# A change to a kernel

A Trainium2 kernel in Tile. Each change is traced through the code before it is run; then its result is given, and at the end why.

## The inputs

From the reference program:

~~~python
kernel_name = 'mk_gnn_ffn_d4_gnn_r8_5af5a5'
~~~

The reference program's inputs, by name, type and shape:

~~~text
x: float32 [1250, 512]
src: int32 [20000]
dst: int32 [20000]
edge_attr_4: float32 [20000, 4]
L0_gnn_W: float32 [512, 512]
L0_gnn_b: float32 [512]
L0_ffn_gate_w: float32 [8, 512]
L0_ffn_gate_b: float32 [8]
L0_ffn_w1: float32 [8, 512, 2048]
L0_ffn_b1: float32 [8, 2048]
L0_ffn_w2: float32 [8, 2048, 512]
L0_ffn_b2: float32 [8, 512]
L1_gnn_W: float32 [512, 512]
L1_gnn_W_edge: float32 [4, 512]
L1_gnn_att_src: float32 [4, 128]
L1_gnn_att_dst: float32 [4, 128]
L1_gnn_att_edge: float32 [4, 128]
L1_gnn_bias: float32 [512]
L1_gnn_gamma: float32 [512]
L1_gnn_beta: float32 [512]
L1_ffn_Wr: float32 [512, 8]
L1_ffn_br: float32 [8]
L1_ffn_W1: float32 [8, 512, 256]
L1_ffn_b1: float32 [8, 256]
L1_ffn_W2: float32 [8, 256, 512]
L1_ffn_b2: float32 [8, 512]
L2_gnn_W1: float32 [512, 1024]
L2_gnn_att_src1: float32 [4, 256]
L2_gnn_att_dst1: float32 [4, 256]
L2_gnn_b1: float32 [1024]
L2_gnn_W2: float32 [1024, 1024]
L2_gnn_att_src2: float32 [4, 256]
L2_gnn_att_dst2: float32 [4, 256]
L2_gnn_b2: float32 [1024]
L2_gnn_fcW: float32 [1024, 512]
L2_gnn_fcb: float32 [512]
L2_ffn_gfc1_w: float32 [512, 512]
L2_ffn_gfc1_b: float32 [512]
L2_ffn_gfc2_w: float32 [8, 512]
L2_ffn_gfc2_b: float32 [8]
L2_ffn_W1: float32 [256, 512]
L2_ffn_b1: float32 [256]
L2_ffn_W2: float32 [512, 256]
L2_ffn_b2: float32 [512]
L2_ffn_ln_g: float32 [512]
L2_ffn_ln_b: float32 [512]
L2_ffn_tv_W1: float32 [8, 256, 512]
L2_ffn_tv_b1: float32 [8, 256]
L2_ffn_tv_W2: float32 [8, 512, 256]
L2_ffn_tv_b2: float32 [8, 512]
L2_ffn_tv_ln_g: float32 [8, 512]
L2_ffn_tv_ln_b: float32 [8, 512]
L3_gnn_W_self: float32 [512, 512]
L3_gnn_W_neigh: float32 [512, 512]
L3_gnn_bias: float32 [512]
L3_gnn_gamma: float32 [512]
L3_gnn_beta: float32 [512]
L3_ffn_W_router: float32 [512, 32]
L3_ffn_b_router: float32 [32]
L3_ffn_W_up: float32 [8, 512, 1365]
L3_ffn_b_up: float32 [8, 1365]
L3_ffn_W_down: float32 [32, 1365, 512]
L3_ffn_b_down: float32 [32, 512]
~~~

## The kernel

This version passes the check below. Parts that the changes do not touch are left out, as marked.

~~~python
from contextlib import ExitStack
from types import SimpleNamespace
import concourse.bass as bass
import concourse.tile as tile
from concourse import mybir
from concourse._compat import with_exitstack
from concourse.masks import make_identity
F32 = mybir.dt.float32
F16 = mybir.dt.float16
BF16 = mybir.dt.bfloat16
I32 = mybir.dt.int32
U32 = mybir.dt.uint32
U16 = mybir.dt.uint16
AF = mybir.ActivationFunctionType
OP = mybir.AluOpType
AX = mybir.AxisListType
ds = bass.ds
N = 1250
E = 20000
D = 512
P = 125
NT = N // P
EJ = E // P
GS = 512
NG = 50
NM = 46
# ... lines 27 to 31 left out
class Net:
    def __init__(self, ctx, tc, a):
# ... lines 34 to 37 left out
        self.stream("wst")
# ... lines 39 to 54 left out
        self.bgrp = c.tile([1, NG], I32, name="bgrp")
        self.wa = [c.tile([128, kt, 8], F32, name=f"wa{j}") for j, kt in ((1, 4), (2, 8))]
        self.mbd = tc.dram_tile([N, N], BF16, name="mbd")
    def pool(self, ctx, name, bufs=1, side=None):
        return ctx.enter_context(self.tc.tile_pool(name=name, bufs=bufs, side=side, reuse_waits="tile"))
    def stream(self, name):
        self.wctx = ExitStack()
        self.wst = self.pool(self.wctx, name, bufs=4)
    def bank(self, name):
        return self.psum.tile([128, 512], F32, name=name, tag="b")
    def weights(self, src, p, n, name, queue=None):
        w = self.wst.tile([128, 2048], F32, name=name, tag="w")
        dst = w[:p, :n]
        if len(src.shape) == 3:
            dst = dst.rearrange("p (k n) -> p k n", k=src.shape[1])
        (queue or self.nc.sync).dma_start(dst, src)
        return dst
# ... lines 72 to 129 left out
    def l0_gnn(self, done):
        nc, tc, a, X, ES, SI = self.nc, self.tc, self.a, self.X, self.ES, self.SI
        W1 = N + 1
        with ExitStack() as ctx:
# ... lines 134 to 139 left out
            with ExitStack() as c2:
                table, rowi = self.grouped(c2)
                w = self.wst.tile([128, 2048], F32, name="g0w", tag="w").rearrange("p (k n) -> p k n", k=4)
                held = [self.wst.tile([128, 2048], F32, name="held", tag="w") for _ in range(3)]
                def records(g):
                    o = nc.sync.value_load(rowi[0:1, g:g + 1], min_val=0, max_val=E)
                    nc.sync.dma_start(ES[:, 4 * g:4 * g + 4, :].rearrange("p t r -> p (t r)"),
                                      table[ds(o, GS), :].rearrange("(p t) r -> p (t r)", p=128))
                for g in range(18):
                    records(g)
                r = self.pool(c2, "ring")
# ... lines 151 to 178 left out
                def counted(g):
# ... lines 180 to 184 left out
                    b = nc.scalar.value_load(self.bgrp[0:1, g:g + 1], min_val=0, max_val=NT - 1)
                    for i, (c0, cn) in enumerate(cols):
                        nc.scalar.copy(S[:, ds(b, 1), c0:c0 + cn], pss[i][:P, None, :cn])
# ... lines 188 to 226 left out
                ET = mybir.EngineType
                with self.rest([ET.PE, ET.DVE, ET.Activation]):
# ... lines 229 to 231 left out
            with ExitStack() as c2:
                r = self.pool(c2, "g0r", bufs=2)
                one = self.pool(c2, "g0d")
# ... lines 235 to 307 left out
    def topk(self, p, wm, ne, k, rows, name, dup=False):
# ... lines 309 to 313 left out
        with ExitStack() as c2:
            q = self.pool(c2, name + "_t")
# ... lines 316 to 329 left out
        idx = p.tile([rows, nr, ne], I32, name=name + "_idx")
# ... lines 331 to 351 left out
        nc, tc, a, X, ne = self.nc, self.tc, self.a, self.X, 8
# ... lines 353 to 374 left out
    def l0_ffn(self, route, nxt):
        nc, tc, a, X = self.nc, self.tc, self.a, self.X
        ne, cap, hid = 8, 187, 2048
        nf = hid // 128
        rows = [(0, 128), (128, cap - 128)]
        xnd, xd = self.f0.xnd, self.f0.xd
        with ExitStack() as ctx:
# ... lines 382 to 392 left out
            for t in range(NT):
                nc.vector.tensor_scalar(nv[:, t, 0:1], self.iota_p[:P, :], float(t * P), None, OP.add)
            spare = p.tile([128, 2], F32, name="f0spare")
            for r in range(2):
                nc.vector.tensor_scalar(spare[:, r:r + 1], self.iota_p, float(N + 128 * r), None, OP.add)
            with ExitStack() as c2:
                pr = self.softmax(c2, self.f0, ne, "f0r")
                q = self.pool(c2, "f0q")
# ... lines 401 to 424 left out
            gi = p.tile([128, ne, 2], I32, name="f0gi")
            si = p.tile([128, ne, 2], I32, name="f0si")
# ... lines 427 to 451 left out
            def turned(e):
                xgt[e] = q.tile([128, 4, cap], F32, name="f0xgt")
                for k in range(4):
                    ps = self.bank("f0_ps")
                    for r, (r0, rn) in enumerate(rows):
                        nc.tensor.transpose(ps[:, r0:r0 + rn], xgs[e][r][:rn, k * 128:(k + 1) * 128],
                                            self.ident[:rn, :rn])
                    self.copy(xgt[e][:, k, :], ps[:, :cap])
            def up(e, c):
                if c == 0:
                    ht[e] = q.tile([128, nf, cap], F32, name="f0ht")
                w = self.weights(a["L0_ffn_w1"][e, c], 128, 2048, "f0w1").rearrange("p (k n) -> p k n", k=4)
                for f in range(4):
                    ps = self.bank("f0_ps1")
                    for k in range(4):
                        nc.tensor.matmul(ps[:, :cap], lhsT=w[:, k, f * 128:(f + 1) * 128],
                                         rhs=xgt[e][:, k, :], start=k == 0, stop=k == 3)
                    ft = 4 * c + f
                    nc.scalar.activation(ht[e][:, ft, :], ps[:, :cap], AF.Gelu, bias=b1[:, e, ft:ft + 1])
            def down(e):
                acc[e] = [self.bank(f"f0_acc{d}") for d in range(4)]
                for c in range(4):
                    w = self.weights(a["L0_ffn_w2"][e, c], 128, 2048, "f0w2").rearrange("p (f n) -> p f n", f=4)
                    for f in range(4):
                        for d in range(4):
                            nc.tensor.matmul(acc[e][d][:, :cap], lhsT=w[:, f, d * 128:(d + 1) * 128],
                                             rhs=ht[e][:, 4 * c + f, :], start=c == 0 and f == 0, stop=c == 3 and f == 3)
# ... lines 479 to 505 left out
            turned(0)
            for e in range(ne):
                up(e, 0)
# ... lines 509 to 513 left out
                for c in range(1, 4):
                    up(e, c)
                if e + 1 < ne:
                    turned(e + 1)
                prepare(e)
                down(e)
# ... lines 520 to 532 left out
    def l1_start(self, ctx):
# ... lines 534 to 543 left out
        f.ctx = ExitStack()
# ... lines 545 to 558 left out
        def prepare(e):
            if e == 1:
                wt = self.weights(a["L1_gnn_WT"].rearrange("p h k -> p (h k)"), 128, 2048, "g1wt")
# ... lines 562 to 577 left out
                nc.vector.tensor_scalar(em[:, 0, :], ps[:, 48:52], 1.0 / E, None, OP.mult)
# ... lines 579 to 584 left out
        def later(i, xt):
            if i == 0:
                f.w = self.weights(a["L1_gnn_W"].rearrange("(k p) n -> p k n", p=128), 128, 2048, "g1w")
# ... lines 588 to 610 left out
    def l1_gnn(self, nxt):
# ... lines 612 to 616 left out
        with ExitStack() as c2:
            self.l1_edges(c2)
        self.stream("wst2")
        done = self.l1_route(nxt)
        with ExitStack() as c2:
            q = self.pool(c2, "g1f")
            q2 = self.pool(c2, "g1f2", bufs=2)
            bb = self.rowbc(q, a["L1_gnn_bias"], D, "g1b")
            gam = q.tile([128, 4], F32, name="g1gam")
            nc.gpsimd.dma_start(gam, a["L1_gnn_gamma"])
            den = q.tile([P, NT, nh], F32, name="g1den")
            nc.vector.tensor_scalar(den, ACC[:, :, :, ch], 1e-16, None, OP.add)
            nc.vector.reciprocal(den, den)
            ps = self.bank("g1_ps3")
            for h in range(nh):
                for i in range(NT):
                    nc.tensor.matmul(ps[:, h * ch:(h + 1) * ch], lhsT=den[:, i, h:h + 1].to_broadcast([P, 128]),
                                     rhs=ACC[:, i, h, 0:ch], start=i == 0, stop=i == NT - 1)
            O = self.f1.norm.xn
            for i in range(NT):
                ov = O[:, i, :].rearrange("p (h c) -> p h c", h=nh)
                if i % 3:
                    nc.vector.tensor_tensor(ov, ACC[:, i, :, 0:ch], den[:, i, :, None].to_broadcast([P, nh, ch]), OP.mult)
                else:
                    for h in range(nh):
                        nc.scalar.activation(ov[:, h], ACC[:, i, h, 0:ch], AF.Copy, scale=den[:, i, h:h + 1])
            mu = q.tile([128, D], F32, name="g1mu")
            nc.vector.scalar_tensor_tensor(mu, ps, 1.0 / N, bb, OP.mult, OP.add)
            nc.vector.tensor_tensor(mu, bb, mu, OP.subtract)
            ps = self.bank("g1_ps4")
            for i in range(NT):
                nc.vector.tensor_tensor(O[:, i, :], O[:, i, :], mu[:P, :], OP.add)
                sq = q2.tile([P, D], F32, name="g1sq")
                nc.scalar.activation(sq, O[:, i, :], AF.Square)
                nc.tensor.matmul(ps, lhsT=self.ones[:P, :], rhs=sq, start=i == 0, stop=i == NT - 1)
            row = q.tile([1, D], F32, name="g1row")
            nc.vector.tensor_copy(row, ps[0:1, :])
            ps = self.bank("g1_ps6")
            for b in range(4):
                nc.tensor.matmul(ps[:, b:b + 1], lhsT=row[:, b * 128:(b + 1) * 128], rhs=self.ones[0:1, 0:1],
                                 start=True, stop=True)
            var = q.tile([128, 4], F32, name="g1var")
            nc.vector.tensor_scalar(var, ps[:, 0:4], 1.0 / N, EPS, OP.mult, OP.add)
            rs = q.tile([128, 4], F32, name="g1rs")
            self.rsqrt(q, rs, var, "g1")
            nc.vector.tensor_tensor(rs, rs, gam, OP.mult)
            dg = q.tile([128, 4, 128], F32, name="g1dg")
            nc.vector.tensor_tensor(dg, self.ident[:, None, :].to_broadcast([128, 4, 128]),
                                    rs[:, :, None].to_broadcast([128, 4, 128]), OP.mult)
            ps = self.bank("g1_ps5")
            nc.tensor.matmul(ps, lhsT=self.ones, rhs=dg.rearrange("p b n -> p (b n)"), start=True, stop=True)
            for i in range(NT):
                nc.vector.tensor_tensor(O[:, i, :], O[:, i, :], ps[:P, :], OP.mult)
                nc.vector.tensor_tensor(X[:, i, :], X[:, i, :], O[:, i, :], OP.add)
                done(i)
    def l1_route(self, ctx):
        nc, a, X, ne = self.nc, self.a, self.X, 8
        f = self.f1 = SimpleNamespace()
        p = f.p = self.pool(ctx, "f1")
        f.xnd = self.tc.dram_tile([N, D], F32, name="f1xn")
        f.norm = Norm(self, ctx, "f1n", keep="rows", scalar=True)
        f.wr = p.tile([128, 4, ne], F32, name="f1wr")
        nc.gpsimd.dma_start(f.wr, a["L1_ffn_Wr"].rearrange("(k p) e -> p k e", p=128))
        f.br = self.rowbc(p, a["L1_ffn_br"], ne, "f1br")
        f.logits = {}
        def later(i, xt):
            if not f.logits:
                f.logits[0] = self.bank("f1_ps")
            for k in range(4):
                nc.tensor.matmul(f.logits[0][:P, i * ne:(i + 1) * ne], lhsT=xt[:, k, :],
                                 rhs=f.wr[:, k, :], start=k == 0, stop=k == 3)
        xts = {}
        def done(i):
            if not f.norm.pair(i, X):
                return
            for j in (i - 1, i):
                nc.gpsimd.dma_start(f.xnd[j * P:(j + 1) * P, :], f.norm.xn[:, j, :])
                xts[j] = f.norm.turned(j)
            for j in (i - 3, i - 2):
                if j >= 0:
                    later(j, xts.pop(j))
            if i == NT - 1:
                for j in (i - 1, i):
                    later(j, xts.pop(j))
# ... lines 701 to 707 stand in the diff
            q = self.pool(ctx, "f1q", bufs=2)
            w4 = self.pool(ctx, "f1w", bufs=4)
            nid = p.tile([P, NT], F32, name="f1nid")
            for t in range(NT):
                nc.vector.tensor_scalar(nid[:, t:t + 1], self.iota_p[:P, :], float(t * P), None, OP.add)
            lt = p.tile([128, 128], F32, name="f1lt")
            nc.vector.tensor_scalar(lt, self.iota[:, :128], self.iota_p, None, OP.is_gt)
            fl = p.tile([P, ne, NT], F32, name="f1fl")
            nc.vector.memset(fl, 1.0)
            nc.vector.memset(fl[:, :, 0:1], 0.0)
            lg = p.tile([P, NT, ne], F32, name="f1lg")
            nc.vector.tensor_tensor(lg, self.f1.logits[0][:P, :NT * ne].rearrange("p (t e) -> p t e", t=NT),
                                    self.f1.br[:P, None, :].to_broadcast([P, NT, ne]), OP.add)
            m8 = p.tile([P, NT, 8], F32, name="f1m8")
            i8 = p.tile([P, NT, 8], U32, name="f1i8")
            for i in range(NT):
                nc.vector.max(m8[:, i, :], lg[:, i, :])
                nc.vector.max_index(i8[:, i, :], m8[:, i, :], lg[:, i, :])
            i1 = p.tile([P, NT], F32, name="f1i1")
            nc.vector.tensor_copy(i1, i8[:, :, 0])
            mk = p.tile([P, ne, NT], F32, name="f1mk")
            nc.vector.tensor_tensor(mk, i1[:, None, :].to_broadcast([P, ne, NT]),
                                    self.iota[:P, :ne, None].to_broadcast([P, ne, NT]), OP.is_equal)
            mkf = mk.rearrange("p e t -> p (e t)")
            ps = self.bank("f1_ps0")
            nc.tensor.matmul(ps[:P, :ne * NT], lhsT=lt[:P, :P], rhs=mkf, start=True, stop=True)
            ps2 = self.bank("f1_ps1")
            nc.tensor.matmul(ps2[:P, :ne * NT], lhsT=self.ones[:P, :P], rhs=mkf, start=True, stop=True)
            tot = p.tile([P, ne, NT], F32, name="f1tot")
            nc.vector.tensor_copy(tot.rearrange("p e t -> p (e t)"), ps2[:P, :ne * NT])
            inc = p.tile([P, ne, NT], F32, name="f1inc")
            nc.vector.tensor_tensor_scan(inc.rearrange("p e t -> p (e t)"), fl.rearrange("p e t -> p (e t)"),
                                         tot.rearrange("p e t -> p (e t)"), 0.0, OP.mult, OP.add)
            n1 = p.tile([P, ne], F32, name="f1n1")
            nc.vector.tensor_scalar(n1, inc[:, :, NT - 1], 127.0, None, OP.add)
            ni = p.tile([P, ne], I32, name="f1ni")
            nc.vector.tensor_copy(ni, n1)
            gi = p.tile([P, ne], I32, name="f1gi")
            nc.vector.tensor_scalar(gi, ni, 7, None, OP.logical_shift_right)
            gn = p.tile([P, ne], F32, name="f1gn")
# ... lines 748 to 753 stand in the diff
            es = p.tile([1, ng], F32, name="f1es")
            nc.vector.tensor_reduce(es, eg, AX.X, OP.add)
            nc.vector.tensor_scalar(es, es, float(ne - 1), None, OP.min)
            ei = p.tile([1, ng], I32, name="f1ei")
            nc.vector.tensor_copy(ei, es)
            nc.vector.tensor_tensor(gend, gend, gn, OP.subtract)
            nc.vector.tensor_tensor(inc, inc, tot, OP.subtract)
            nc.vector.scalar_tensor_tensor(inc, gend[:, :, None].to_broadcast([P, ne, NT]), 128.0, inc,
                                           OP.mult, OP.add)
            nc.vector.tensor_tensor(inc.rearrange("p e t -> p (e t)"), inc.rearrange("p e t -> p (e t)"),
                                    ps[:P, :ne * NT], OP.add)
            nc.vector.tensor_tensor(inc, inc, mk, OP.mult)
            pos = p.tile([P, NT], F32, name="f1pos")
            nc.vector.tensor_reduce(pos, inc.rearrange("p e t -> p t e"), AX.X, OP.add)
            posi = p.tile([P, NT], I32, name="f1posi")
            nc.vector.tensor_copy(posi, pos)
            qi = p.tile([P, 2, NT], I32, name="f1qi")
            nc.vector.tensor_scalar(qi[:, 0], posi, 127, None, OP.bitwise_and)
            nc.vector.tensor_scalar(qi[:, 1], posi, 7, None, OP.logical_shift_right)
            qf = p.tile([P, 2, NT], F32, name="f1qf")
            nc.vector.tensor_copy(qf, qi)
            sl = p.tile([P, NT, 128], F16, name="f1sl")
            nc.vector.tensor_tensor(sl, self.iota[:P, None, :128].to_broadcast([P, NT, 128]),
                                    qf[:, 0, :, None].to_broadcast([P, NT, 128]), OP.is_equal)
            gr = p.tile([P, NT, ng], F32, name="f1gr")
            nc.vector.tensor_tensor(gr, self.iota[:P, None, :ng].to_broadcast([P, NT, ng]),
                                    qf[:, 1, :, None].to_broadcast([P, NT, ng]), OP.is_equal)
            gn16 = p.tile([P, NT, ng], F16, name="f1gn16")
            nc.vector.tensor_tensor(gn16, gr, nid[:, :, None].to_broadcast([P, NT, ng]), OP.mult)
            ps = self.bank("f1_ps5")
            for t in range(NT):
                nc.tensor.matmul(ps[:, :ng], lhsT=sl[:, t, :], rhs=gn16[:, t, :], start=t == 0, stop=t == NT - 1)
            node = p.tile([128, ng], I32, name="f1node")
            nc.vector.tensor_copy(node, ps[:, :ng])
            xg, xt, w, b, h = {}, {}, {}, {}, {}
            def fetched(g):
                xg[g] = w4.tile([128, D], F32, name="f1xg")
                self.gather(xg[g], xnd, node[:, g:g + 1])
                r = nc.sync.value_load(ei[0:1, g:g + 1], min_val=0, max_val=ne - 1)
                w[g] = self.weights(a["L1_ffn_w"][ds(r, 1), :, :].rearrange("o p n -> (o p) n"), 128, 4 * hid + 2 * D, "f1w")
                b[g] = w4.tile([128, D + 2], F32, name="f1b")
                nc.sync.dma_start(b[g], a["L1_ffn_b"][ds(r, 1), :, :].rearrange("o p n -> (o p) n"))
            def turned(g):
                ps = self.bank("f1_ps2")
                for k in range(4):
                    nc.tensor.transpose(ps[:, k * 128:(k + 1) * 128], xg[g][:, k * 128:(k + 1) * 128], self.ident)
                xt[g] = q.tile([128, 4, 128], F32, name="f1xt")
                self.copy(xt[g].rearrange("p k n -> p (k n)"), ps)
            def up(g):
                w1 = w[g][:, :4 * hid].rearrange("p (k n) -> p k n", k=4)
                ps = self.bank("f1_ps3")
                for f in range(2):
                    for k in range(4):
                        nc.tensor.matmul(ps[:, f * 128:(f + 1) * 128], lhsT=w1[:, k, f * 128:(f + 1) * 128],
                                         rhs=xt[g][:, k, :], start=k == 0, stop=k == 3)
                h[g] = q.tile([128, 2, 128], F32, name="f1h")
                for f in range(2):
                    nc.scalar.activation(h[g][:, f, :], ps[:, f * 128:(f + 1) * 128], AF.Relu,
                                         bias=b[g][:, D + f:D + f + 1])
            def down(g):
                w2 = w[g][:, 4 * hid:4 * hid + 2 * D].rearrange("p (k n) -> p k n", k=2)
                ps = self.bank("f1_ps4")
                for f in range(2):
                    nc.tensor.matmul(ps, lhsT=h[g][:, f, :], rhs=w2[:, f, :], start=f == 0, stop=f == 1)
                y = q.tile([128, D], F32, name="f1y")
                nc.vector.tensor_tensor(y, ps, b[g][:, :D], OP.add)
# ... lines 820 to 831 stand in the diff
            for i in range(NT):
                o = q2.tile([P, D], F32, name="f1og")
                self.gather(o, ys, posi[:, i:i + 1])
                nc.vector.tensor_tensor(X[:, i, :], X[:, i, :], o, OP.add)
                done(i)
    def row_to_dram(self, pool, dst, src, n, name):
        row = pool.tile([8, N], F32, name=name, tag="row")[:n, :]
        for c0, cn in CHUNKS:
            ps = self.bank(name + "_ps")
            for i in range(cn // P):
                self.nc.tensor.transpose(ps[:n, i * P:(i + 1) * P], src[:, c0 // P + i, :], self.ident[:P, :P])
            self.copy(row[:, c0:c0 + cn], ps[:n, :cn])
        self.nc.gpsimd.dma_start(dst, row)
    def gat(self, HT, H, kt, wa, W, bias, name):
        nc, tc = self.nc, self.tc
        nh = 4
        thirds = [(0, 417), (417, 417), (834, 416)]
        asd = tc.dram_tile([2 * nh, N], F32, name=name + "_as")
        qd = tc.dram_tile([2 * nh, N], F32, name=name + "_qd")
        dd = tc.dram_tile([2 * nh, N], F32, name=name + "_dd")
        with ExitStack() as ctx:
            p = self.pool(ctx, name)
            bc = p.tile([128, 2 * nh], F32, name=name + "_b")
            nc.gpsimd.dma_start(bc, bias)
            AC = p.tile([P, NT, 2 * nh], F32, name=name + "_ac")
            A8 = p.tile([P, NT, nh], F32, name=name + "_a8")
            A2 = p.tile([P, NT, nh], F32, name=name + "_a2")
            Q = p.tile([P, NT, nh, 2], F32, name=name + "_q")
            mx = p.tile([P, NT, nh], F32, name=name + "_mx")
            tiny = p.tile([128, 1], F32, name=name + "_tiny")
            nc.vector.memset(tiny, 1e-16)
            rows = self.wst.tile([128, 2048], F32, name=name + "_rows", tag="w")[:2 * nh, :N]
            qm = self.pool(ctx, name + "m", bufs=3)
            qt = self.pool(ctx, name + "t", bufs=7)
            def wide(rows, what):
                return qt.tile([rows, N], F32, name=name + what, tag="t")
            pss = [self.bank(f"{name}_ps{c}") for c in range(3)]
            for k in range(kt):
                for c, (c0, cn) in enumerate(thirds):
                    nc.tensor.matmul(pss[c][:2 * nh, :cn], lhsT=wa[:, k, :], rhs=HT[:, k, c0:c0 + cn],
                                     start=k == 0, stop=k == kt - 1)
            for c, (c0, cn) in enumerate(thirds):
                nc.scalar.copy(rows[:, c0:c0 + cn], pss[c][:2 * nh, :cn])
            nc.sync.dma_start(asd, rows)
            asb = []
            for h in range(nh):
                t = wide(128, "_asb")
                nc.sync.dma_start(t, asd[h:h + 1, :].to_broadcast([128, N]))
                asb.append(t[:P, :])
            ps = self.bank(name + "_ps4")
            for i in range(NT):
                nc.tensor.transpose(ps[:P, i * 8:i * 8 + 8], rows[:, i * P:(i + 1) * P], self.ident[:8, :8])
            nc.vector.tensor_copy(AC, ps[:P, :NT * 8].rearrange("p (t e) -> p t e", t=NT))
            nc.vector.tensor_scalar(A8, AC[:, :, 0:nh], 0.8, None, OP.mult)
            nc.vector.tensor_scalar(A2, AC[:, :, 0:nh], 0.2, None, OP.mult)
            ws = [[self.weights(W[hf, g], 128, 2048, name + "w").rearrange("p (k n) -> p k n", k=4)
                   for g in range(kt // 4)] for hf in range(2)]
            def maxima(h0, tiles=range(NT)):
                if h0 not in junks:
                    junks[h0] = wide(P, "_junk")
                junk = junks[h0]
                for i in tiles:
                    mb = qm.tile([P, N], BF16, name=name + "_mb")
                    nc.gpsimd.dma_start(mb, self.mbd[i * P:(i + 1) * P, :])
                    for h in (h0, h0 + 1):
                        nc.vector.tensor_tensor_reduce(junk, mb, asb[h], 1.0, -3e38, OP.add, OP.max,
                                                       accum_out=mx[:, i, h:h + 1])
                if tiles[-1] < NT - 1:
                    return
                m, d, q = mx[:, :, h0:h0 + 2], AC[:, :, nh + h0:nh + h0 + 2], Q[:, :, h0:h0 + 2, :]
                nc.vector.tensor_tensor(m, m, d, OP.add)
                nc.vector.scalar_tensor_tensor(m, m, 0.2, m, OP.mult, OP.max)
                nc.vector.tensor_tensor(q[:, :, :, 0], d, m, OP.subtract)
                nc.vector.scalar_tensor_tensor(q[:, :, :, 1], d, 0.2, m, OP.mult, OP.subtract)
            junks = {}
            def turned(h0):
                q = Q[:, :, h0:h0 + 2, :]
                qr = wide(4, "_qr")
                for c0, cn in CHUNKS:
                    ps = self.bank(name + "_ps5")
                    for i in range(cn // P):
                        nc.tensor.transpose(ps[:4, i * P:(i + 1) * P],
                                            q[:, c0 // P + i].rearrange("p h j -> p (h j)"), self.ident[:P, :P])
                    nc.scalar.copy(qr[:, c0:c0 + cn], ps[:4, :cn])
                nc.sync.dma_start(qd[2 * h0:2 * h0 + 4, :], qr)
# ... lines 917 to 924 left out
            def terms(h):
                qb[h] = []
                for j in range(2):
                    t = self.wst.tile([128, 2048], F32, name=name + "_qb", tag="w")[:, :N]
# ... lines 929 to 933 left out
            turned(0)
# ... lines 935 to 1017 left out
            for n, (h, s) in enumerate(steps):
                if late and n < 5:
                    maxima(2, range(2 * n, 2 * n + 2))
                if n == 5:
                    turned(2)
# ... lines 1023 to 1037 left out
    def l2_norm(self, ctx):
# ... lines 1039 to 1042 left out
        f.ctx = ExitStack()
        nm = Norm(self, f.ctx, "g2n", side="right", scalar=True)
        def done(i):
            if nm.pair(i, X):
                for j in (i - 1, i):
                    nm.turned(j, f.HT[:, 0:4, j * P:(j + 1) * P])
        return done
    def l2_gnn(self, ctx, nxt):
        nc, a, X, HT = self.nc, self.a, self.X, self.g2.HT
        self.g2.ctx.close()
        with ctx:
            with ExitStack() as c2:
                q = self.pool(c2, "g2h")
# ... lines 1056 to 1059 left out
            with ExitStack() as c2:
                q = self.pool(c2, "g2f", side="right")
# ... lines 1062 to 1065 left out
                ws = [self.weights(fw[c], 128, 2048, "g2fw") for c in range(2)]
# ... lines 1067 to 1081 left out
    def l2_start(self, ctx):
        nc, a, ne = self.nc, self.a, 8
# ... lines 1084 to 1102 left out
        for r, nm in ((0, "b"), (32, "g")):
            base = self.rowbc(p, a["L2_ffn_ln_" + nm], D, "f2ln" + nm)
            nc.gpsimd.dma_start(tv[r:r + 8, :], a["L2_ffn_tv_ln_" + nm])
            f.ln[nm] = base, tv, r
    def merged_norm(self, nm):
        nc = self.nc
        base, tv, r = self.f2.ln[nm]
# ... lines 1110 to 1115 left out
    def l2_ffn(self, start):
        nc, a, X, f2 = self.nc, self.a, self.X, self.f2
        ne, hid = 8, 256
        gb1, g2w, g2b, g2c, b1, tb1, tb2, p = f2.gb1, f2.g2w, f2.g2b, f2.g2c, f2.b1, f2.tb1, f2.tb2, f2.p
        XN, XNT = f2.norm.xn, f2.norm.xnt
        with ExitStack() as ctx:
            for i in range(NT):
                f2.norm.turned(i)
            w = self.weights(a["L2_ffn_gfc1_w"].rearrange("(k p) n -> p k n", p=128), 128, 2048, "f2gw")
# ... lines 1125 to 1152 left out
            c2 = ExitStack()
            t2 = self.pool(c2, "f2t", bufs=4, side="right")
            for nm, kt in (("W1", 4), ("W2", 2)):
                m[nm] = p.tile([128, 4 * hid], F32, name="f2m" + nm).rearrange("p (k n) -> p k n", k=kt)
                nc.sync.dma_start(m[nm], a["L2_ffn_" + nm].rearrange("(k p) n -> p k n", p=128))
                tv = a["L2_ffn_tv_" + nm].rearrange("e (k p) n -> e p k n", p=128)
                for e in range(0, ne, 2):
                    t = (self.wst if nm == "W1" else t2).tile([128, 2, kt, 4 * hid // kt], F32, name="f2tv", tag="w")
                    for j in range(2):
                        nc.sync.dma_start(t[:, j], tv[e + j])
                        tvs[nm, e + j] = t[:, j]
            def merged(nm, c0, c1):
                o = m[nm][:, :, c0:c1]
                for e in range(ne):
                    nc.vector.scalar_tensor_tensor(o, tvs[nm, e][:, :, c0:c1], g[:, e:e + 1], o, OP.mult, OP.add)
            h = p.tile([128, 2, N], F32, name="f2h")
            def up(f):
                for c0, cn in CHUNKS:
                    ps = self.bank("f2_ps4")
                    for k in range(4):
                        nc.tensor.matmul(ps[:, :cn], lhsT=m["W1"][:, k, f * 128:(f + 1) * 128],
                                         rhs=XNT[:, k, c0:c0 + cn], start=k == 0, stop=k == 3)
                    nc.scalar.activation(h[:, f, c0:c0 + cn], ps[:, :cn], AF.Relu, bias=b1[:, f:f + 1])
# ... lines 1176 to 1178 left out
            up(0)
            merged("W1", 128, 256)
            up(1)
# ... lines 1182 to 1188 left out
            c2.close()
            done = start()
            nm = Norm(self, ctx, "f2l", bufs=2)
            for i in range(NT):
# ... lines 1193 to 1198 left out
                self.add_normed(nm, i, XN[:, i, :], lng)
                done(i)
    def add_normed(self, nm, i, h, gamma):
        nc, X = self.nc, self.X
        o = nm.tile(i, h, o=h)
        nc.vector.tensor_tensor(o, o, gamma[:P, :], OP.mult)
        nc.vector.tensor_tensor(X[:, i, :], X[:, i, :], o, OP.add)
    def l3_start(self, ctx):
# ... lines 1207 to 1210 left out
        wn = self.weights(a["L3_gnn_W_neigh"].rearrange("(k p) n -> p k n", p=128), 128, 2048, "g3wn")
        ws = self.weights(a["L3_gnn_W_self"].rearrange("(k p) n -> p k n", p=128), 128, 2048, "g3ws")
# ... lines 1213 to 1235 left out
    def l3_gnn(self, done):
        nc, X, f = self.nc, self.X, self.g3
        with ExitStack() as ctx:
            q = self.pool(ctx, "g3q", bufs=2)
            nm = Norm(self, ctx, "g3l", bufs=2)
            for i in range(NT):
# ... lines 1242 to 1248 left out
                self.add_normed(nm, i, h, f.gam)
                done(i)
    def l3_route(self, ctx, out):
        nc, tc, a, X, ne = self.nc, self.tc, self.a, self.X, 32
# ... lines 1253 to 1273 left out
    def l3_ffn(self, out, route):
        nc, tc, a, X = self.nc, self.tc, self.a, self.X
        ne, gs, k, ff = 32, 4, 39, 1365
# ... lines 1277 to 1280 left out
        with ExitStack() as ctx:
# ... lines 1282 to 1285 left out
            with ExitStack() as c2:
                pr = self.softmax(c2, self.f3, ne, "f3r")
# ... lines 1288 to 1290 left out
            ng = ne // gs
# ... lines 1292 to 1306 left out
            def up(g, c):
                if c == 0:
                    ht[g] = q.tile([128, nf, gs * k], F32, name="f3ht")
                    nc.gpsimd.memset(ht[g][64:96, nf - 1, :], 1.0)
                f0 = 4 * c
                cn = min(512, ff - f0 * 128)
                w = self.weights(a["L3_ffn_W_up"][g, :, 4 * f0 * 128:4 * (f0 * 128 + cn)], 128, 4 * cn, "f3wu")
                w = w.rearrange("p (k n) -> p k n", k=4)
                for f in range(f0, min(f0 + 4, nf)):
                    ps = self.bank("f3_ps1")
                    o = (f - f0) * 128
                    for i in range(4):
                        nc.tensor.matmul(ps[:fr[f], :gs * k], lhsT=w[:, i, o:o + fr[f]], rhs=xgt[g][:, i, :],
                                         start=i == 0, stop=i == 3)
                    nc.scalar.activation(ht[g][:fr[f], f, :], ps[:fr[f], :gs * k], AF.Silu,
                                         bias=bu[:fr[f], g, f:f + 1])
            def down(g, ph):
                j0 = ph // 2 * 2
                f0, f1 = halves[ph % 2]
                if ph % 2 == 0:
                    acc[g, j0] = self.bank("f3_ps2")
                ps = acc[g, j0]
                ws = []
                for j in range(j0, j0 + 2):
                    e = g * gs + j
                    w = wdp.tile([128, 6, D], F32, name="f3wd")
                    full = min(f1, nf - 1) - f0
                    nc.sync.dma_start(w[:, :full, :].rearrange("p f n -> p (f n)"),
                                      a["L3_ffn_W_down"][e, :, f0 * D:(f0 + full) * D])
                    if f1 == nf:
                        nc.sync.dma_start(w[:96, full, :], a["L3_ffn_W_down_last"][e])
                    ws.append(w)
                for f in range(f0, f1):
                    n = 128 if f < nf - 1 else 96
                    for h in range(2):
                        j = j0 + h
                        nc.tensor.matmul(ps[64 * h:64 * h + k, :], lhsT=ht[g][:n, f, j * k:(j + 1) * k],
                                         rhs=ws[h][:n, f - f0, :], start=f == 0, stop=f == nf - 1)
                if ph % 2:
                    for h in range(2):
                        e = g * gs + j0 + h
                        y = q.tile([k, D], F32, name=f"f3y{h}")
                        nc.vector.tensor_scalar(y, ps[64 * h:64 * h + k, :], sel[64 * h:64 * h + k, 0, e:e + 1], None,
                                                OP.mult)
                        self.scatter_add(out, idx[:k, 0, e:e + 1], y)
            gathered(0)
            for c in range(3):
                up(0, c)
            gathered(1)
            for g in range(ng):
                for ph in range(4):
                    down(g, ph)
                    if ph < 3 and g + 1 < ng:
                        up(g + 1, ph)
                    if ph == 1 and g + 2 < ng:
                        gathered(g + 2)
    def edge_bits(self):
# ... lines 1364 to 1369 left out
        with ExitStack() as c3:
            r = self.pool(c3, "g1b")
            d0 = r.tile([128, ST], F32, name="g1d0")
            nc.vector.tensor_scalar(d0, ES[:, :, 1], float(2 ** nb - 1), None, OP.min)
            x = r.tile([128, ST], I32, name="g1x0")
            nc.vector.tensor_copy(x, d0)
            xp = r.tile([128, 1], I32, name="g1xp0")
# ... lines 1377 to 1379 left out
            nc.vector.memset(T[:, :, 2 * nb:nr], -float(nb) * C)
# ... lines 1381 to 1386 left out
            xs = [x, r.tile([128, ST], I32, name="g1x1")]
            for b in range(nb):
# ... lines 1389 to 1392 left out
                yp = r.tile([128, 1], I32, name=f"g1yp{b}")
# ... lines 1394 to 1405 left out
    def l1_edges(self, ctx):
# ... lines 1407 to 1420 left out
        def gathers(g, after=False):
            G = gq.tile([128, 4, tw], F32, name="G")
            ix, o = SI, 4 * g
            if after:
                ix, o = q8.tile([128, 4], I32, name="ix"), 0
# ... lines 1426 to 1452 left out
        def turned(g):
            for k in range(4):
                nc.tensor.transpose(tr[:P, k * 128:(k + 1) * 128], st[g]["oh"][:, k, :], self.ident)
            ohT = st[g]["ohT"] = q4.tile([P, GS], F32, name="ohT")
            nc.scalar.copy(ohT, tr[:P, :])
# ... lines 1458 to 1461 left out
        def maxima(g):
# ... lines 1463 to 1468 left out
            b = v["b"] = nc.vector.value_load(self.bgrp[0:1, g:g + 1], min_val=0, max_val=NT - 1)
            M = AM[:, ds(b, 1), nh:]
            nc.vector.tensor_tensor(gm, gm, AM[:, ds(b, 1), 0:nh], OP.add)
# ... lines 1472 to 1475 left out
            nc.vector.tensor_copy(mn, AM[:, ds(b, 1), :])
# ... lines 1477 to 1480 left out
        def fetched(g):
            for k in range(4):
                nc.tensor.matmul(mg[:, g % 2 * 4 + k, :], lhsT=st[g]["ohT"][:, k * 128:(k + 1) * 128],
                                 rhs=st[g]["mn"][:, 0, :], start=True, stop=True)
# ... lines 1485 to 1510 left out
        def added(g):
            b, co = st.pop(g)["b"], pr[g // 2]["co"][:, g % 2, :]
            for h in range(nh):
                dst = ACC[:, ds(b, 1), h, :]
# ... lines 1515 to 1524 left out
        E = mybir.EngineType
        with self.tc.manual_schedule(engines={E.DVE, E.Activation, E.PE}):
            for j in range(2):
                gathers(j)
            for i in range(-2, NP + 1):
# ... lines 1530 to 1542 left out
                one(turned, i + 1, 0)
# ... lines 1544 to 1559 left out
                one(turned, i + 1, 1)
                at(coded, i + 2)
                for j in range(2):
                    one(fetched, i + 1, j)
# ... lines 1564 to 1568 left out
        with self.rest([E.PE, E.DVE, E.Activation, E.Pool]):
            for i in range(NP, NG // 2):
# ... lines 1571 to 1575 left out
                for g in (2 * i, 2 * i + 1):
                    turned(g)
                    spread(g)
                    maxima(g)
                for g in (2 * i, 2 * i + 1):
                    fetched(g)
# ... lines 1582 to 1587 left out
    def rest(self, engines):
        E = mybir.EngineType
        flag = self.nc.values_load(self.more[0:1, 0:1], engines=engines, min_val=0, max_val=NG - NM)
        return self.tc.If(flag != 0)
    def edges(self, ctx):
        p = self.pool(ctx, "edges", side="right")
        self.ES = p.tile([128, ST, REC], F32, name="ES")
        self.SI = p.tile([128, ST], I32, name="SI")
        self.first = p.tile([128, NG], F32, name="first")
        self.more = p.tile([1, 1], I32, name="more")
        self.easum = p.tile([80, 4], F32, name="easum")
    def l2_scores(self, p):
        nc, a = self.nc, self.a
        n = 0
        for c, kt in enumerate((4, 8)):
# ... lines 1603 to 1607 left out
            for b0 in range(0, 8, nb):
                w = self.weights(a[f"L2_gnn_WT{c + 1}"][b0 // nb], 128, 2048, "wa_w").rearrange("p (b k) -> p b k", b=nb)
# ... lines 1610 to 1621 left out
    def slots(self, p, wm, cap, name, between):
        nc = self.nc
        ne, nj = 8, 16
        S1 = p.tile([P, NT, ne], F32, name=name + "_s1")
        with ExitStack() as c2:
            c2.enter_context(self.tc.manual_schedule(engines={mybir.EngineType.PE}))
            q = self.pool(c2, name + "s")
            pi = q.tile([128, 1], I32, name=name + "_pi")
            nc.vector.tensor_copy(pi, self.iota_p)
            j = q.tile([128, 1], I32, name=name + "_j")
            nc.vector.tensor_scalar(j, pi, nj - 1, None, OP.bitwise_and)
            ei = q.tile([128, 1], I32, name=name + "_ei")
# ... lines 1634 to 1637 left out
            nc.vector.tensor_scalar(lo, ef, float(nj), None, OP.mult)
# ... lines 1639 to 1641 left out
            nc.vector.tensor_scalar(same, dif, float(nj), None, OP.is_lt)
            nc.vector.scalar_tensor_tensor(same, dif, 0.0, same, OP.is_ge, OP.mult)
            base = q.tile([128, 1], I32, name=name + "_base")
            nc.vector.memset(base, 0)
            V = q.tile([128, N], F32, name=name + "_v")
            wr = q.tile([P, NT, ne, nj], F32, name=name + "_wr")
            nc.vector.tensor_copy(wr, wm[:, :, :, None].to_broadcast([P, NT, ne, nj]))
            for c0, cn in CHUNKS:
                ps = self.bank(name + "_ps")
                for i in range(cn // P):
                    nc.tensor.transpose(ps[:, i * P:(i + 1) * P], wr[:, c0 // P + i].rearrange("p e j -> p (e j)"),
# ... lines 1653 to 1655 left out
            T = q.tile([128, 1], I32, name=name + "_t")
            cnt = q.tile([128, 1], F32, name=name + "_cnt")
            ge = q.tile([128, 1], F32, name=name + "_ge")
            top = q.tile([128, 1], I32, name=name + "_top")
            for sh in (26, 22, 18, 14, 10, 6, 2, 0):
# ... lines 1661 to 1664 left out
                nc.vector.tensor_scalar(ge, cnt, float(cap), 1.0 if sh else 0.25, OP.is_ge, OP.mult)
# ... lines 1666 to 1673 left out
            nc.vector.tensor_scalar(n1, n1, -1.0, float(cap), OP.mult, OP.add)
# ... lines 1675 to 1692 left out
    def grouped(self, ctx):
        nc, tc, a = self.nc, self.tc, self.a
        EP, EQ = 80, E // 80
        table = tc.dram_tile([E + GS, REC], F32, name="table")
        p = self.pool(ctx, "ord")
        di = p.tile([EP, EQ + 1], I32, name="di")
        si = p.tile([EP, EQ], I32, name="si")
# ... lines 1700 to 1709 left out
        nc.sync.dma_start(table[E:, :].rearrange("(p t) r -> p t r", p=128), none)
# ... lines 1711 to 1717 left out
        nc.scalar.dma_start(table[:E, :].rearrange("(p j) r -> p (j r)", p=EP), rec.rearrange("p j r -> p (j r)"))
# ... lines 1719 to 1722 left out
        for b in range(1, NT):
            nc.vector.tensor_scalar(ge, df[:, :EQ], float(P * b), None, OP.is_ge, OP.add, accum_out=cn[:, b - 1:b])
        ps = self.bank("ord_ps")
        nc.tensor.matmul(ps[:, :NT], lhsT=self.ones[:EP, :], rhs=cn, start=True, stop=True)
        wrong = p.tile([1, 1], I32, name="wrong")
        nc.vector.tensor_copy(wrong, ps[0:1, NT - 1:NT])
        G = p.tile([128, NT + 1], F32, name="G")
        nc.vector.memset(G[:, 0:1], float(E))
# ... lines 1731 to 1734 left out
        ngi = p.tile([128, NT], I32, name="ngi")
        nc.vector.tensor_scalar(ngi, cnt, float(GS - 1), float(GS), OP.add, OP.max)
        nc.vector.tensor_scalar(ngi, ngi, 9, None, OP.logical_shift_right)
        ng = p.tile([128, NT], F32, name="ng")
        nc.vector.tensor_copy(ng, ngi)
        start = p.tile([128, NT], F32, name="start")
        nc.vector.tensor_tensor_scan(start, self.ones[:, :NT], ng, 0.0, OP.mult, OP.add)
        nc.vector.tensor_tensor(start, start, ng, OP.subtract)
        nc.vector.tensor_tensor(self.more, start[0:1, NT - 1:], ng[0:1, NT - 1:], OP.add)
        nc.vector.tensor_scalar(self.more, self.more, NM, -NM, OP.max, OP.add)
        off = p.tile([128, NT], F32, name="off")
        nc.vector.tensor_scalar(off, G[:, :NT], -1.0, float(E), OP.mult, OP.add)
        w = p.tile([128, NT], F32, name="w")
        nc.vector.scalar_tensor_tensor(w, start, -float(GS), off, OP.mult, OP.add)
# ... lines 1749 to 1759 left out
        nc.vector.scalar_tensor_tensor(row, self.iota[:, :NG], float(GS), row, OP.mult, OP.add)
        rowi = p.tile([1, NG], I32, name="rowi")
        nc.vector.tensor_scalar(rowi, row[0:1, :], float(E), None, OP.min)
# ... lines 1763 to 1767 left out
        nc.vector.tensor_scalar(first, gb, -1.0, float(P), OP.add, OP.mult)
        ET = mybir.EngineType
        flag = nc.values_load(wrong[0:1, 0:1], engines=[ET.Pool, ET.DVE, ET.PE], min_val=0, max_val=E)
        with tc.If(flag != 0):
            with ExitStack() as c2:
                q = self.pool(c2, "rank")
# ... lines 1774 to 1780 left out
                for b in range(NT):
                    nc.vector.tensor_scalar(oh, df[:, :EQ], float(P * b), None, OP.is_ge)
                    nc.vector.scalar_tensor_tensor(oh, df[:, :EQ], float(P * (b + 1)), oh, OP.is_lt, OP.mult)
# ... lines 1784 to 1787 left out
                add = q.tile([EP, NT], F32, name="add")
# ... lines 1789 to 1792 left out
                for b in range(NT):
                    nc.vector.tensor_scalar(oh, df[:, :EQ], float(P * b), None, OP.is_ge)
                    nc.vector.scalar_tensor_tensor(oh, df[:, :EQ], float(P * (b + 1)), oh, OP.is_lt, OP.mult)
                    nc.vector.scalar_tensor_tensor(oh, sc[:, b, :], add[:, b:b + 1], oh, OP.add, OP.mult)
                    nc.vector.tensor_tensor(pos, pos, oh, OP.add)
                posi = q.tile([EP, EQ], I32, name="posi")
# ... lines 1799 to 1806 left out
class Norm:
# ... lines 1808 to 1849 left out
    def tile(self, i, x, vector=False, o=None):
        self.stats(i, x)
        self.scales(i, i + 1)
        return self.out(i, x, vector, o)
# ... lines 1854 to 1860 left out
    def lagged(self, i, later):
        if i > 0:
            self.turns[i - 1] = self.turned(i - 1)
        if i > 1:
            later(i - 2, self.turns.pop(i - 2))
        if i == NT - 1:
            self.turns[i] = self.turned(i)
            for j in (i - 1, i):
                later(j, self.turns.pop(j))
    def turned(self, i, t=None):
        o, nc = self.outs.pop(i), self.n.nc
        ps = self.n.bank(self.name + "_ps")
        for k in range(4):
            nc.tensor.transpose(ps[:, k * P:(k + 1) * P], o[:, k * 128:(k + 1) * 128], self.n.ident[:P, :P])
        if t is not None:
            pass
        elif self.xnt is not None:
            t = self.xnt[:, :, i * P:(i + 1) * P]
        else:
            t = self.q.tile([128, 4, P], F32, name=self.name + "_t")
        (nc.scalar.copy if self.scalar else self.n.copy)(t, ps[:, :4 * P].rearrange("p (k n) -> p k n", k=4))
        return t
@with_exitstack
def tile_gnn(ctx: ExitStack, tc: tile.TileContext, a, out: bass.AP):
    n = Net(ctx, tc, a)
    f1, g2, f2, g3 = ExitStack(), ExitStack(), ExitStack(), ExitStack()
    with ExitStack() as c2:
        n.edges(c2)
        route = ExitStack()
        n.l0_gnn(n.l0_start(route))
        n.l0_ffn(route, c2)
# ... lines 1892 to 1897 left out
    route = ExitStack()
# ... lines 1899 to 1920 left out
def _layout_l1f(i):
# ... lines 1922 to 1924 left out
    i["L1_ffn_w"] = np.concatenate([
# ... lines 1926 to 1987 left out
~~~

## The check

Each version is built for the chip and then run in the instruction-level simulator with its race detector on. The run must end, and the outputs must be finite and agree with the reference within bounds. A version can fail by a data race, a semaphore race, a deadlock, NaN or inf, wrong values, a read of memory that it has not written, or a refusal by the build. The simulator fills memory that was never written with NaN and refuses most reads of bytes that still belong to an earlier tile. Tile gives a tile its slot at its first write; tiles of one tag take their slots in the order in which the code first writes them, while other ready work may be reordered; a deadlock over slots is found when the kernel is built.

## Change 1, to the kernel above

~~~diff
--- before.py
+++ after.py
@@ -701,7 +701,7 @@
         return done
     def l1_ffn(self, done):
         nc, tc, a, X = self.nc, self.tc, self.a, self.X
-        ne, hid, ng = 8, 256, 17
+        ne, hid, ng, nm = 8, 256, 17, 13
         ys = tc.dram_tile([ng * 128, D], F32, name="f1ys")
         with ExitStack() as ctx:
             p, xnd = self.f1.p, self.f1.xnd
@@ -748,6 +748,8 @@
             nc.vector.tensor_copy(gn, gi)
             gend = p.tile([P, ne], F32, name="f1gend")
             nc.vector.tensor_tensor_scan(gend, self.ones[:P, :ne], gn, 0.0, OP.mult, OP.add)
+            more = p.tile([1, 1], I32, name="f1more")
+            nc.vector.tensor_scalar(more, gend[0:1, ne - 1:], float(nm), -float(nm), OP.max, OP.add)
             eg = p.tile([1, ng, ne], F32, name="f1eg")
             nc.vector.tensor_tensor(eg, self.iota[0:1, :ng, None].to_broadcast([1, ng, ne]),
                                     gend[0:1, None, :].to_broadcast([1, ng, ne]), OP.is_ge)
@@ -820,12 +822,21 @@
                 nc.scalar.dma_start(ys[g * 128:(g + 1) * 128, :], y)
             for g in range(2):
                 fetched(g)
+            E = mybir.EngineType
+            flag = nc.values_load(more[0:1, 0:1], engines=[E.PE, E.DVE, E.Activation, E.Pool, E.SP], min_val=0,
+                                  max_val=ng - nm)
+            with tc.If(flag != 0):
+                for g in range(nm, ng):
+                    fetched(g)
+                    turned(g)
+                    up(g)
+                    down(g)
             turned(0)
-            for g in range(ng):
-                if g + 2 < ng:
+            for g in range(nm):
+                if g + 2 < nm:
                     fetched(g + 2)
                 up(g)
-                if g + 1 < ng:
+                if g + 1 < nm:
                     turned(g + 1)
                 down(g)
             q2 = self.pool(ctx, "f1o", bufs=4)
~~~

### Trace

1. Hunks in order.
 - `nm = 13` is a new local of `l1_ffn`; `ng` stays 17.
 - `more` is a new [1,1] I32 tile in `p`, written by VectorE from `gend[0:1, 7:8]`.
 - `E = mybir.EngineType` is a new local, and `flag` is a register value loaded from `more` on five engines.
 - A new `tc.If(flag != 0)` holds groups 13..16. It touches tags `f1xg` and `f1b` of `w4` (4 slots), tag `w` of `self.wst` (4 slots), `f1xt`, `f1h` and `f1y` of `q` (2 slots), PSUM tag `b`, and `ys` rows 1664..2175.
 - The main loop shrinks from 17 to 13 trips, with its bounds changed from `ng` to `nm`.

2. Names. `E` becomes local in the whole function, while the module has `E = 20000`. Does any line of `l1_ffn` use `E` before the assignment? The body is printed whole, diff context included, and its bounds are written with `ne`, `ng`, `hid`, `NT`, `P` and `D`. The nested functions do not use `E` either, so nothing is unbound. `nm` and `more` collide with nothing.

3. The instruction `nc.vector.tensor_scalar(more, gend[0:1, ne - 1:], float(nm), -float(nm), OP.max, OP.add)`. The input is [1,1] F32 in SBUF, and so is the output except that its type is I32. Both start at partition 0. The immediates are fp32, and values are integers up to 17, exact. The result is max(total, 13) − 13. Total is the sum over 8 experts of ceil(n_e/128) with sum n_e = 1250; each ceil is at most (n_e + 127)/128, so the sum is at most (1250 + 1016)/128 = 17.7, hence 17. `more` lies in 0..4, matching `max_val=ng - nm` = 4.

4. Order around `gend`. It is written by `tensor_tensor_scan(gend, ...)`, read by `more`, and later overwritten by `tensor_tensor(gend, gend, gn, OP.subtract)`. Does `more` see the cumulative sum or the exclusive one? Its line stands before the subtract, and Tile tracks both the read-after-write and the write-after-read, so it sees the inclusive sum. The last element is the total number of groups. `values_load` reads `more` after its only write.

5. Which engines act inside the If? `fetched` uses the gather (its body is left out), `nc.sync.value_load` and two loads on SP. `turned` uses PE and `self.copy`. `up` uses PE and ScalarE. `down` uses PE, VectorE and `nc.scalar.dma_start`. The list names PE, DVE, Activation, Pool and SP, which is all five. No engine can be left without the flag.

6. Group coverage. With `flag` = 0, groups 0..12 run and groups 13..16 do not. Does anything read `ys` rows 1664 and above? `posi` is built from `inc`, which is (exclusive group start)·128 plus rank within the expert. The exclusive start comes from the in-place subtraction on `gend`. A node of expert e has a group index below the inclusive `gend[e]`, which is at most total, so at most 13. Its largest row is 13·128 − 1 = 1663. `self.gather(o, ys, posi[:, i:i + 1])` therefore names only rows written by groups 0..12. With total 15, `flag` = 2 and all four groups 13..16 run; groups 15 and 16 carry expert index clamped to 7 by `OP.min` and `node` 0 from an all-zero one-hot column, valid reads whose rows are never fetched.

7. Main loop by hand. Before the If: `fetched(0)`, `fetched(1)`. After it: `turned(0)`. Trip g=0: 0+2<13, `fetched(2)`, `up(0)`, `turned(1)`, `down(0)`. Trip 6: `fetched(8)`, `up(6)`, `turned(7)`, `down(6)`. Trip 10: `fetched(12)`. Trip 11: no fetch, `up(11)`, `turned(12)`, `down(11)`. Trip 12: `up(12)`, `down(12)`. Each of 0..12 is fetched, turned, upped and downed once. In the If, each g is fetched before it is turned, and turned before `up`. No dictionary key is missing.

8. Slots across the If, the place of most doubt. At entry, groups 0 and 1 hold two of four slots in `f1xg`, `f1b` and `w`; their readers (`turned(0)`, `up(0)`, `down(0)` and those of 1) come after the If. First writes per tag run 0, 1, 13, 14, 15, 16, 2, 3, ... Group 13 takes the third slot, group 14 the fourth. Does group 15 need the slot of group 0, whose last reader lies after the If? That would be a cycle under a strict rotation. Tile's scheduler allocates slots from a free pool, so group 15 takes whatever is free. `w[13]` has its last reader in `down(13)`, `b[13]` in the add of `down(13)`, and `xg[13]` in `turned(13)`; all are inside the If and precede `fetched(15)` in code. Group 16 likewise follows `down(14)`. Thus two free slots serve four groups, and no wait reaches past the block.

9. Other holders of `wst`. The stream was renewed as `wst2` in `l1_gnn`, and `l1_ffn` itself draws from it only in `fetched`. Whether left-out lines of the driver hold further slots there is not visible. The original body kept up to three groups (g, g+1, g+2) live; here 0, 1 and one more suffice, so the need is no greater.

10. `q` and PSUM. At the If nothing of `f1xt`, `f1h` or `f1y` is live, since `turned(0)` follows it. `f1_ps5` was last read by the copy into `node`. Inside, each of `f1_ps2`, `f1_ps3` and `f1_ps4` is evacuated within its function. In `up`, two accumulation groups in one bank are sequential, f=0 finishing before f=1 begins; the second `start` clears bits, not data, as the Trainium skill says of PSUM, so the first result survives.

11. The skipped path and ordering. The If is scheduled as a discrete unit, with Tile issuing all semaphores. After it, `fetched(2)` may reuse a slot last used by groups 13..16; the dependency is on tile accesses that Tile tracks. DMAs in the block write `ys` rows disjoint from the main loop's. The final gathers follow all `ys` writers through Tile's DRAM tracking. DMA completion is carried by semaphores, so the issuing queues SP and ACT need no order between them.

12. Size and legality. `more` adds one small padded tile to `p`. The SBUF total cannot be formed from the printed lines, and the growth is tiny. `values_load` from an I32 tile has the same form as `self.more[0:1, 0:1]` in `rest`, here with SP added; SP already reads `ei` with `value_load`.

13. Weighing. No certain fault was found. The riskiest new access is the slot for `fetched(15)` while groups 0 and 1 hold theirs across the block; it closes on the release of group 13 by `down(g)` within the block and on free-pool allocation. The remaining doubt is a slot deadlock found at the build if allocation rotated instead. The next riskiest is unwritten `ys` rows, closed by the total bounding `posi`. The forecast is a pass.

Verdict before the run: it passes the check (chance of passing: 77 in 100).

### Result

The version deadlocked.

~~~text
DeadlockException: Deadlock detected!
Tile f1xg_12133 (needed by I-12132, BassTileConditionalBlock from kernel.py::828) is waiting for a slot of tag 'f1xg' (without tag= or offset=, a tile's tag is its name) of pool 'f1w' (bufs=4); only 2 of that tag's slots are held (by f1xg_12084, f1xg_12101), but this control-flow block can't start until as many are free as its body uses.
If the tiles on a line above must be live at the same time, raise bufs= for their tag or give some of them another tag.
  line 1995, in kernel: with _tile.TileContext(nc) as tc:
~~~

## Trying a fix

The message says that the conditional block waits for slots of tag `f1xg` in pool `f1w` (bufs=4), with 2 held, because a block cannot start until as many slots are free as its body uses. The two holders are `xg[0]` and `xg[1]`, written by the two prefetches. Their last readers, `turned(0)` and `turned(1)`, stand after the new `tc.If`. The body writes four `f1xg` tiles, groups 13 to 16, so the block and the holders wait for each other. Reuse inside the body, on which step 8 relied, comes too late. `f1b` and tag `w` have the same pattern. As long as its body draws on these tags with four slots each, the block therefore has to stand where nothing of them is live. Moving the two prefetches below it frees all three tags at once, without the space that more `bufs` would cost.

~~~diff
--- before.py
+++ after.py
@@ -821,6 +821,4 @@
                 nc.vector.tensor_tensor(y, ps, b[g][:, :D], OP.add)
                 nc.scalar.dma_start(ys[g * 128:(g + 1) * 128, :], y)
-            for g in range(2):
-                fetched(g)
             E = mybir.EngineType
             flag = nc.values_load(more[0:1, 0:1], engines=[E.PE, E.DVE, E.Activation, E.Pool, E.SP], min_val=0,
@@ -832,4 +830,6 @@
                     up(g)
                     down(g)
+            for g in range(2):
+                fetched(g)
             turned(0)
             for g in range(nm):
~~~

First writes of each tag now run 13, 14, 15, 16, 0, 1, 2 and so on, so no group of the main loop can take a slot before the block starts. `f1xg` and `f1b` have all four slots free, and `q` has nothing live. No space is added. The remaining risk is a tile of tag `w` or a PSUM bank that left-out code holds past this point, which the first message may have hidden. A pass is likely. Chance of passing: 85 in 100.

The patched version passed the check.

The pass bears out the cause: with the two prefetches below the block, nothing holds its slots at entry, though the version was not run on a chip. It does not show how the body's use is counted. The patch cures the fault for the check. It gives up the overlap of the first two fetches with the flag and the block. Placing the block after the main loop would keep that prefetch; no run tested it.

## Why change 1 failed

The deciding rule is in the message: a control-flow block asks for the slots of its body at entry, not tile by tile. The number it asks for is not printed. It is likely all four: the `q` tags, with `bufs=2`, also get four tiles each in the body and pass, which fits a count capped at `bufs`. Before the change there was no block: each tile waited alone, with at most three groups live on four slots.

On a chip. The build stops while the instructions are being ordered, so no program exists and nothing reaches a chip.

On a chip. The build stops while the instructions are being ordered, so no program exists and nothing reaches a chip.

The trace in hindsight. Step 8 went wrong. It says "Thus two free slots serve four groups, and no wait reaches past the block", on the assumption that slots are granted tile by tile inside the block. Step 11 states that the If "is scheduled as a discrete unit", yet that was never applied to slots. Comparing the slots left at entry with the four `fetched(g)` calls, and seeing `turned(0)` below the block, showed the danger.

Step 9 falls by the same rule: "0, 1 and one more suffice" counts straight-line liveness, while tag `w` also meets the block with two of its four slots held. Step 13 names the slot for `fetched(15)` as the main risk, but looks for the wait in the middle of the block rather than at its start. The patched version differs from the traced one only in where groups 0 and 1 are fetched.

To carry over. When a control-flow block is inserted, for instance between a prefetch and its consumers, count for each tag of its body the slots held at the block's entry by tiles that the body does not use and whose last use comes after it, and require the rest to cover what the body uses, which is likely at most `bufs`. Starting the prefetch after the block avoids the conflict here.
